# Splitting the last transposed-token high/low conversion into column pieces, and a shorter TensorE warm-up

A Trainium2 kernel in raw Bass, reviewed for correctness before it was run.

## The reference

~~~python
import numpy as np
import jax
import jax.numpy as jnp
def _softmax(x, axis=-1):
    return jax.nn.softmax(x, axis=axis)
def _gelu(x):
    return jax.nn.gelu(x, approximate=True)
def _silu(x):
    return jax.nn.silu(x)
def _sigmoid(x):
    return jax.nn.sigmoid(x)
def _layernorm(x, axis=-1, eps=1e-05):
    m = jnp.mean(x, axis=axis, keepdims=True)
    v = jnp.var(x, axis=axis, keepdims=True)
    return (x - m) / jnp.sqrt(v + eps)
def _scatter_add(tgt, idx, src, axis=0):
    return tgt.at[idx].add(src)
def _segment_sum(src, seg, n):
    return jax.ops.segment_sum(src, seg, n)
kernel_name = 'mk_adaln_ffn_d1_seqx_r8_1f7107'
def setup_inputs(seed: int=0):
    np.random.seed(seed)
    _w = jnp.asarray
    def _rec_inputs():
        import jax
        import jax.numpy as jnp
        _rk = jax.random.key(seed)
        x = -7.109e-05 + 0.9999 * jax.random.normal(jax.random.fold_in(_rk, 1), (32, 32, 256), jnp.float32)
        _lenS = 32 - jax.random.randint(jax.random.fold_in(_rk, 7), (32,), 0, max(1, 32 // 4) + 1, jnp.int32)
        _lenS2 = 32 - jax.random.randint(jax.random.fold_in(_rk, 8), (32,), 0, max(1, 32 // 4) + 1, jnp.int32)
        itok_B_1_198 = jax.random.randint(jax.random.fold_in(_rk, 11), (32,), 1, 199, jnp.int32)
        return (x, itok_B_1_198)
    x, itok_B_1_198 = _rec_inputs()
    def _L0_cond_setup():
        import jax, jax.numpy as jnp
        import numpy as np
        B, C, T = (128, 32, 256)
        S, D = (200, 32)
        key = jax.random.key(seed)
        k1, k2, k3 = jax.random.split(key, 3)
        x = jax.random.normal(k1, (B, C, T), dtype=jnp.float32)
        conditions = jax.random.randint(k2, (B,), 0, S, dtype=jnp.int64)
        weights = jax.random.normal(k3, (S, C, D), dtype=jnp.float32) / jnp.sqrt(jnp.float32(C))
        return {'x': x, 'conditions': conditions, 'weights': weights}
    _L0_cond_all = _L0_cond_setup()
    _L0_cond_in = {k: v for k, v in _L0_cond_all.items() if k in ('weights',)}
    del _L0_cond_all
    def _L0_ffn_setup():
        import jax, jax.numpy as jnp
        import numpy as np
        from jax import lax
        DIM = 256
        E = 8
        K = 2
        RANK = 32
        CAP_FACTOR = 1.25
        def gelu(x):
            return jax.nn.gelu(x, approximate=False)
        def _moe_forward(x, gate_w, w1, b1, w2, b2, wd, wu, sw1, sb1, sw2, sb2, swd, swu):
            B, S, D = x.shape
            T = B * S
            cap = max(1, int(T * CAP_FACTOR / E))
            xt = x.reshape(T, D)
            logits = xt @ gate_w
            probs_full = jax.nn.softmax(logits, axis=-1)
            top_p, top_i = lax.top_k(probs_full, K)
            out = jnp.zeros_like(xt)
            for k in range(K):
                e = top_i[:, k]
                w = top_p[:, k]
                onehot = jax.nn.one_hot(e, E, dtype=jnp.int32)
                pos_all = jnp.cumsum(onehot, axis=0) - 1
                pos = jnp.take_along_axis(pos_all, e[:, None], axis=1)[:, 0]
                keep = pos < cap
                pos_c = jnp.where(keep, pos, cap)
                buf = jnp.zeros((E, cap, D), x.dtype).at[e, pos_c].set(xt * keep[:, None].astype(x.dtype), mode='drop')
                h = gelu(jnp.einsum('ecd,edf->ecf', buf, w1) + b1[:, None, :])
                y = jnp.einsum('ecf,efd->ecd', h, w2) + b2[:, None, :]
                a = jnp.einsum('ecr,erd->ecd', gelu(jnp.einsum('ecd,edr->ecr', buf, wd)), wu)
                y = y + a
                tok = y[e, jnp.minimum(pos_c, cap - 1)]
                out = out + tok * keep[:, None].astype(x.dtype) * w[:, None]
            sh = gelu(xt @ sw1 + sb1) @ sw2 + sb2
            sh = sh + gelu(xt @ swd) @ swu
            out = out + 0.2 * sh
            return out.reshape(B, S, D)
        key = jax.random.key(seed)
        ks = jax.random.split(key, 16)
        s = 0.02
        d, h = (DIM, 4 * DIM)
        inp = {'x': jax.random.normal(ks[0], (4, 256, d), dtype=jnp.float32), 'gate_w': jax.random.normal(ks[1], (d, E), dtype=jnp.float32) * s, 'w1': jax.random.normal(ks[2], (E, d, h), dtype=jnp.float32) * s, 'b1': jnp.zeros((E, h), dtype=jnp.float32), 'w2': jax.random.normal(ks[3], (E, h, d), dtype=jnp.float32) * s, 'b2': jnp.zeros((E, d), dtype=jnp.float32), 'wd': jax.random.normal(ks[4], (E, d, RANK), dtype=jnp.float32) * s, 'wu': jax.random.normal(ks[5], (E, RANK, d), dtype=jnp.float32) * s, 'sw1': jax.random.normal(ks[6], (d, h), dtype=jnp.float32) * s, 'sb1': jnp.zeros((h,), dtype=jnp.float32), 'sw2': jax.random.normal(ks[7], (h, d), dtype=jnp.float32) * s, 'sb2': jnp.zeros((d,), dtype=jnp.float32), 'swd': jax.random.normal(ks[8], (d, RANK), dtype=jnp.float32) * s, 'swu': jax.random.normal(ks[9], (RANK, d), dtype=jnp.float32) * s}
        return inp
    _L0_ffn_all = _L0_ffn_setup()
    _L0_ffn_in = {k: v for k, v in _L0_ffn_all.items() if k in ('gate_w', 'w1', 'b1', 'w2', 'b2', 'wd', 'wu', 'sw1', 'sb1', 'sw2', 'sb2', 'swd', 'swu')}
    del _L0_ffn_all
    return {'x': x, 'itok_B_1_198': itok_B_1_198, 'L0_cond_weights': _L0_cond_in['weights'], 'L0_ffn_gate_w': _L0_ffn_in['gate_w'], 'L0_ffn_w1': _L0_ffn_in['w1'], 'L0_ffn_b1': _L0_ffn_in['b1'], 'L0_ffn_w2': _L0_ffn_in['w2'], 'L0_ffn_b2': _L0_ffn_in['b2'], 'L0_ffn_wd': _L0_ffn_in['wd'], 'L0_ffn_wu': _L0_ffn_in['wu'], 'L0_ffn_sw1': _L0_ffn_in['sw1'], 'L0_ffn_sb1': _L0_ffn_in['sb1'], 'L0_ffn_sw2': _L0_ffn_in['sw2'], 'L0_ffn_sb2': _L0_ffn_in['sb2'], 'L0_ffn_swd': _L0_ffn_in['swd'], 'L0_ffn_swu': _L0_ffn_in['swu']}
def reference(x, itok_B_1_198, L0_cond_weights, L0_ffn_gate_w, L0_ffn_w1, L0_ffn_b1, L0_ffn_w2, L0_ffn_b2, L0_ffn_wd, L0_ffn_wu, L0_ffn_sw1, L0_ffn_sb1, L0_ffn_sw2, L0_ffn_sb2, L0_ffn_swd, L0_ffn_swu):
    import jax
    import jax.numpy as jnp
    def _L0_cond_ref(x, conditions, weights):
        import jax, jax.numpy as jnp
        import numpy as np
        B, C, T = (128, 32, 256)
        S, D = (200, 32)
        w = weights[conditions]
        return jnp.einsum('bct,bcd->bdt', x, w)
    def _L0_ffn_ref(x, gate_w, w1, b1, w2, b2, wd, wu, sw1, sb1, sw2, sb2, swd, swu):
        import jax, jax.numpy as jnp
        import numpy as np
        from jax import lax
        DIM = 256
        E = 8
        K = 2
        RANK = 32
        CAP_FACTOR = 1.25
        def gelu(x):
            return jax.nn.gelu(x, approximate=False)
        def _moe_forward(x, gate_w, w1, b1, w2, b2, wd, wu, sw1, sb1, sw2, sb2, swd, swu):
            B, S, D = x.shape
            T = B * S
            cap = max(1, int(T * CAP_FACTOR / E))
            xt = x.reshape(T, D)
            logits = xt @ gate_w
            probs_full = jax.nn.softmax(logits, axis=-1)
            top_p, top_i = lax.top_k(probs_full, K)
            out = jnp.zeros_like(xt)
            for k in range(K):
                e = top_i[:, k]
                w = top_p[:, k]
                onehot = jax.nn.one_hot(e, E, dtype=jnp.int32)
                pos_all = jnp.cumsum(onehot, axis=0) - 1
                pos = jnp.take_along_axis(pos_all, e[:, None], axis=1)[:, 0]
                keep = pos < cap
                pos_c = jnp.where(keep, pos, cap)
                buf = jnp.zeros((E, cap, D), x.dtype).at[e, pos_c].set(xt * keep[:, None].astype(x.dtype), mode='drop')
                h = gelu(jnp.einsum('ecd,edf->ecf', buf, w1) + b1[:, None, :])
                y = jnp.einsum('ecf,efd->ecd', h, w2) + b2[:, None, :]
                a = jnp.einsum('ecr,erd->ecd', gelu(jnp.einsum('ecd,edr->ecr', buf, wd)), wu)
                y = y + a
                tok = y[e, jnp.minimum(pos_c, cap - 1)]
                out = out + tok * keep[:, None].astype(x.dtype) * w[:, None]
            sh = gelu(xt @ sw1 + sb1) @ sw2 + sb2
            sh = sh + gelu(xt @ swd) @ swu
            out = out + 0.2 * sh
            return out.reshape(B, S, D)
        return _moe_forward(x, gate_w, w1, b1, w2, b2, wd, wu, sw1, sb1, sw2, sb2, swd, swu)
    x = x + _L0_ffn_ref(_L0_cond_ref(x, itok_B_1_198, L0_cond_weights), L0_ffn_gate_w, L0_ffn_w1, L0_ffn_b1, L0_ffn_w2, L0_ffn_b2, L0_ffn_wd, L0_ffn_wu, L0_ffn_sw1, L0_ffn_sb1, L0_ffn_sw2, L0_ffn_sb2, L0_ffn_swd, L0_ffn_swu)
    return x
_drawn_inputs = setup_inputs
def setup_inputs(seed=0):
    import zlib
    import numpy as np
    out = dict(_drawn_inputs(seed))
    spreads = {'L0_ffn_b1': (0.0, 0.8),
     'L0_ffn_b2': (0.0, 0.318),
     'L0_ffn_sb1': (0.0, 0.8),
     'L0_ffn_sb2': (0.0, 0.374)}
    factors = {'L0_ffn_wd': 8.0, 'L0_ffn_wu': 8.0, 'L0_ffn_swd': 8.0, 'L0_ffn_swu': 8.0}
    for name, (base, spread) in spreads.items():
        noise = np.random.default_rng([zlib.crc32(name.encode()), seed]).standard_normal(out[name].shape)
        drawn = base * np.exp(spread * noise) if base else spread * noise
        out[name] = jnp.asarray(drawn.astype(out[name].dtype))
    for name, factor in factors.items():
        out[name] = (out[name] * factor).astype(out[name].dtype)
    return out
~~~

## The kernel before

This version passed the check below.

Parts that the change does not touch are left out, as marked.

~~~python
from contextlib import ExitStack
import concourse.bass as bass
from concourse import mybir
F32 = mybir.dt.float32
F32R = mybir.dt.float32r
BF16 = mybir.dt.bfloat16
I32 = mybir.dt.int32
U32 = mybir.dt.uint32
ALU = mybir.AluOpType
ACT = mybir.ActivationFunctionType
AX_X = mybir.AxisListType.X
P = 128
B, C, D = 32, 32, 256
T = B * C
NT = T // P
SPT = P // C
E, K = 8, 2
H = 4 * D
RANK = 32
CAP = int(T * 1.25 / E)
SLOTS = K * CAP
SHARED_SCALE = 0.2
KD = D // P
NF = H // P
HT = NF + 1
HALF = T // 2
HTILES = HALF // P
QUARTER = HALF // 2
QTILES = QUARTER // P
EARLY = HTILES + QTILES
LAST = E + 2
ROW = D + 4
VALUES = 5
ST = (SLOTS + P - 1) // P
ST_ROWS = [min(P, SLOTS - s * P) for s in range(ST)]
LEAST = K * T // E
TILES = [ST] * (E - 1) + [LEAST // P]
SCATTERS = sum(TILES)
CHUNKS = 4
LATE_LO = 1
FC = H // CHUNKS
FT = NF // CHUNKS
FEW = 2 * P + P // 4
STEP = P // 8
COUNT_AT = 4
MAP_AT = 2
TOKENS_AFTER = (3, 4, 5, 6)
ROWS_FROM = E // 2
STEPS_AT = (2, 4)
SIZES = [FEW - STEP * sum(r >= s for s in STEPS_AT) for r in range(E)]
WARM_UP = 6
ON_DVE, ON_ACT, ON_POOL = ((1, 0), (1, 1)), ((0, 3), (0, 2), (1, 3)), ((0, 1), (0, 0), (1, 2))
OUT_OF_REACH = -1.0e30
PAST_END = float(1 << 20)
N_BIAS1, N_SBIAS1 = E * NF, NF
N_BIAS = N_BIAS1 + N_SBIAS1
LOW = 3 * RANK
LOW_GATE = LOW + 2 * E
def build(nc, x, itok, cond_w, gate_w, w1, b1, w2, b2, wd, wu, sw1, sb1, sw2, sb2, swd, swu, out, slot_rows, cond_rows):
    with ExitStack() as ctx:
        def sb(name, shape, dt=F32):
            return ctx.enter_context(nc.sbuf_tensor(name, shape, dt))
        def bank(name):
            return ctx.enter_context(nc.psum_tensor(name, [P, 512], F32))
        def sem(name):
            return ctx.enter_context(nc.semaphore(name))
        hid_ps = [bank(f"hid_ps{i}") for i in range(3)]
        y_ps = [bank(f"y_ps{i}") for i in range(2)]
        turn_ps = [bank(f"turn_ps{i}") for i in range(2)]
        row_ps = bank("row_ps")
        ident = sb("ident", [P, P])
        before = sb("before", [P, P], BF16)
        ones = sb("ones", [P, P], BF16)
        rank_of = sb("rank_of", [P, NT, E])
        used = sb("used", [P, K, E])
        used_by = sb("used_by", [P, E])
        count16 = sb("count16", [P, K, E])
        tie = sb("tie", [P, E])
        is_more = sb("is_more", [P, E, E])
        rank_at = sb("rank_at", [P, E])
        has_rank = sb("has_rank", [P, E, E])
# ... lines 82 to 129 left out
        base = sb("base", [P, NT, D])
        xct_h = sb("xct_h", [P, KD, T], F32R)
        xct_l = sb("xct_l", [P, KD, T], F32R)
        slot_in = [sb(f"slot_in{i}", [P, ST, D]) for i in range(2)]
        xs_h = sb("xs_h", [P, KD, SLOTS], F32R)
# ... lines 135 to 151 left out
        wu_s = [sb(f"wu_s{i}", [P, D], F32R) for i in range(2)]
        gelu_f = sb("gelu_f", [P, 3, HALF])
        scores = token_row[0:2 * E, :, :].rearrange("p t f -> p (t f)")[:, 0:T]
        xct_f = base[:, :, :].rearrange("p t f -> p (t f)").rearrange("p (k n) -> p k n", k=KD)
        cond_t = gelu_f[0:C, :, :].rearrange("p r n -> p (r n)")[:, 0:C * B]
        hid_h = sb("hid_h", [P, NF, HALF], F32R)
        hid_l = sb("hid_l", [P, NF, HALF], F32R)
        low_s = sb("low_s", [P, HALF], F32R)
        low_last = xct_h[:, 0, 0:QUARTER]
        itok_in = sem("itok_in")
        x_loaded = [sem(f"x_loaded{h}") for h in range(2)]
# ... lines 163 to 183 left out
        xct_made = sem("xct_made")
        xct_hi = sem("xct_hi")
        xct_lo = sem("xct_lo")
        xct_kept = sem("xct_kept")
        rows_made = sem("rows_made")
# ... lines 189 to 227 left out
        base_done = sem("base_done")
        sums_back = sem("sums_back")
        y_copied = sem("y_copied")
        y_turned = sem("y_turned")
        y_weighted = sem("y_weighted")
        slots_turned = sem("slots_turned")
        slots_hi = sem("slots_hi")
        slots_lo = sem("slots_lo")
        side_math = sem("side_math")
        sources_known = sem("sources_known")
        slots_sided = sem("slots_sided")
        x_v = x.rearrange("b c f -> (b c) f").rearrange("(t p) f -> p t f", p=P)
        out_v = out[0:T, :].rearrange("(t p) f -> p t f", p=P)
        spare_v = out[T:T + SLOTS, :].rearrange("(p j) f -> p j f", p=64)
        cond_v = cond_w.rearrange("s c d -> s (c d)")
        cond_dc = cond_g[:, :].rearrange("b (c d) -> b d c", c=C)
        diag_v = cond_t.rearrange("c (d t g) -> c g t d", d=C, g=SPT)
        sw1_v = sw1.rearrange("(k p) f -> p k f", p=P)
        swd_v = swd.rearrange("(k p) r -> p k r", p=P)
        sw2_v = sw2.rearrange("(t p) f -> p t f", p=P)
        x_rows = slot_rows.rearrange("a b -> (a b)")[0:T * D].rearrange("(t f) -> t f", f=D)
        x_rows_v = x_rows.rearrange("(t p) f -> p t f", p=P)
        w1_v = w1.rearrange("e (k p) f -> e p k f", p=P)
        w2_v = w2.rearrange("e (t p) f -> e p t f", p=P)
        wd_v = wd.rearrange("e (k p) r -> e p k r", p=P)
        def hid_count(u, j):
            return u * HT + (j + 1) - (1 if u == LAST else 0)
        def diag_part(half, g):
            d = slice(half * (C // 2), (half + 1) * (C // 2))
            return cond_diag[g * C:(g + 1) * C, :, g * C + d.start:g * C + d.stop], diag_v[:, g, :, d]
        def hid_before(v):
            return v * HT
        def wd_pair(v, par):
            if v > 0:
                return wd_h[par][:, :, :, :], wd_l[par][:, :, :, :]
            return [w[:, :, 0:LOW].rearrange("p k (g r) -> p k g r", g=3) for w in (low_gate_h, low_gate_l)]
        def made_count(u, j):
            if u == 1 and j == 0:
                return 2
            return hid_count(u, j) + (1 if u == 0 and j > 0 else 0)
        def hid_banks(u):
            if u == 0:
                six = [hid_ps[2], y_ps[1], y_ps[0], hid_ps[0], hid_ps[1], turn_ps[1]]
                return six + six[:HT - len(six)]
            if u == 1:
                return [row_ps] + [hid_ps[j % 3] for j in range(1, HT)]
            return turn_ps + hid_ps + turn_ps[:1] + hid_ps
        def hid_bank(u, j):
            return hid_banks(u)[j]
        def held_by(u, j):
            tiles = [i for i in range(1 if u == LAST else 0, j) if hid_banks(u)[i] is hid_banks(u)[j]]
            return tiles[-1] if tiles else None
        token_bank = [hid_bank(0, j) for j in TOKENS_AFTER]
        rows_bank = [y_ps[0], y_ps[1], row_ps]
        def rows_tiles(e):
            return [ST - 1] * (TILES[e] == ST) + list(range(ST - 1))
        TURNED_AT = 2
        def y_before(v):
            return EARLY + sum(KD if e < ROWS_FROM else TILES[e] for e in range(v - 2))
        block = ctx.enter_context(nc.Block())
        @block.sync
        def _(sp):
            at_rank = {}
            def load_first(v):
# ... lines 292 to 299 left out
                for g in range(3):
                    sp.dma_start(wu_raw[g * RANK:(g + 1) * RANK, :], wu[e] if v <= E else swu).then_inc(wu_in, 16)
                sp.dma_start(wu_raw[LOW:LOW + 2, :],
                             (b2[e] if v <= E else sb2).partition_broadcast(2)).then_inc(wu_in, 16)
                sp.wait_ge(w1_lo, v * CHUNKS)
                sp.dma_start(w1_raw[:, :, :], w1_v[e] if v <= E else sw1_v).then_inc(w1_in, 16)
            def load_second(v):
                sp.wait_ge(w2_lo, v * CHUNKS)
                sp.dma_start(w2_raw[:, :, :], w2_v[at_rank[v]] if v <= E else sw2_v).then_inc(w2_in, 16)
            sp.dma_start(itok_col[:, :], itok.rearrange("(b a) -> b a", a=1)).then_inc(itok_in, 16)
            sp.dma_start(x_in[:, 0:HTILES, :], x_v[:, 0:HTILES, :]).then_inc(x_loaded[0], 16)
# ... lines 311 to 321 left out
            for h in range(2):
                sp.wait_ge(rows_copied, (h + 1) * NT // 4)
                half = slice(h * HTILES, (h + 1) * HTILES)
                sp.dma_start(x_rows_v[:, half, :], token_row[:, half, :]).then_inc(x_rows_out[h], 16)
            load_first(1)
# ... lines 327 to 348 left out
        def _(pool):
# ... lines 350 to 400 left out
            def combine(e, par):
                pool.wait_ge(y_weighted, e * ST + 1)
                if e > 0:
                    pool.wait_ge(combined, e * (16 * ST))
                for i, s in enumerate(rows_tiles(e) if e >= ROWS_FROM else range(ST)):
                    n = ST_ROWS[s]
                    if i > 0:
# ... lines 408 to 414 left out
            pool.wait_ge(diag_zero, 1)
            for i, (half, g) in enumerate(ON_POOL):
                pool.wait_ge(cond_turned, half + 1)
                pool.tensor_copy(*diag_part(half, g)).then_inc(diag_pool, 1)
# ... lines 419 to 429 left out
            def rank_experts():
# ... lines 431 to 433 left out
                rank(pool.tensor_tensor(tie[:, :], count16[:, 0, :], count16[:, 1, :], ALU.add))
                rank(pool.tensor_tensor(tie[:, :], tie[:, :], col_of[:, 0, :], ALU.subtract))
                rank(pool.tensor_tensor(is_more[:, :, :], tie[:, :].unsqueeze(1).to_broadcast([P, E, E]),
                                        tie[:, :].unsqueeze(2).to_broadcast([P, E, E]), ALU.subtract))
                rank(pool.tensor_scalar(is_more[:, :, :], is_more[:, :, :], 0.0, None, ALU.is_gt))
                rank(pool.tensor_tensor(is_more[:, :, 0:4], is_more[:, :, 0:4], is_more[:, :, 4:8], ALU.add))
                rank(pool.tensor_tensor(is_more[:, :, 0:2], is_more[:, :, 0:2], is_more[:, :, 2:4], ALU.add))
                rank(pool.tensor_tensor(rank_at[:, :], is_more[:, :, 0], is_more[:, :, 1], ALU.add))
                rank(pool.tensor_tensor(has_rank[:, :, :], rank_at[:, :].unsqueeze(1).to_broadcast([P, E, E]),
                                        row_of[:, :, :], ALU.subtract))
                rank(pool.tensor_scalar(has_rank[:, :, :], has_rank[:, :, :], 0.0, None, ALU.is_equal))
                rank(pool.tensor_tensor(is_more[:, :, :], has_rank[:, :, :], col_of[:, :, :], ALU.mult))
# ... lines 446 to 448 left out
                pool.tensor_copy(order[:, :], tie[:, :]).then_inc(order_known, 1)
                for i, s in enumerate(STEPS_AT):
                    ins = pool.tensor_scalar(steps_down[:, i, :], rank_at[:, :], float(s), float(STEP), ALU.is_ge, ALU.mult)
                ins.then_inc(rank_ready, 1)
# ... lines 453 to 476 left out
        def _(act):
            act.dma_start(bias_rows[0:N_BIAS1, :], b1.rearrange("e (t p) -> (e t) p", p=P)).then_inc(biases_in, 16)
            act.dma_start(bias_rows[N_BIAS1:N_BIAS1 + N_SBIAS1, :],
                          sb1.rearrange("(t p) -> t p", p=P)).then_inc(biases_in, 16)
            def w1_chunk(v, par, c):
                if c == 0:
                    act.wait_ge(w1_in, 16 * (v + 1))
                act.activation(w1_h[par][:, :, c * FC:(c + 1) * FC], w1_raw[:, :, c * FC:(c + 1) * FC],
                               ACT.Copy).then_inc(w1_hi, 1)
            def w2_chunk(v, par, c):
                if c == 0:
                    act.wait_ge(w2_in, 16 * (v + 1))
                    if v >= 2:
                        act.wait_ge(y_made, y_before(v))
                act.activation(w2_h[par][:, c * FT:(c + 1) * FT, :], w2_raw[:, c * FT:(c + 1) * FT, :],
                               ACT.Copy).then_inc(w2_hi, 1)
            act.wait_ge(warm_set, 1)
            act.activation(warm_act[:, :], warm_act[:, :], ACT.Gelu)
            act.wait_ge(gate_in, 16)
            act.activation(low_gate_h[:, :, LOW:LOW + E], gate_raw[:, :, :], ACT.Copy).then_inc(gate_hi, 1)
            act.wait_ge(diag_zero, 1)
            for half, g in ON_ACT:
                act.wait_ge(cond_turned, half + 1)
                act.activation(*diag_part(half, g), ACT.Copy).then_inc(diag_act, 1)
            act.wait_ge(bias_turned, 1)
            act.activation(bias_t[:, :], row_ps[:, 0:N_BIAS], ACT.Copy).then_inc(bias_ready, 1)
            def xct_hi_half(h):
                for k in range(KD):
                    act.wait_ge(xct_made, h * KD + k + 1)
                    src = hid_ps[k] if h == 0 else turn_ps[k]
                    act.activation(xct_h[:, k, h * HALF:(h + 1) * HALF], src[:, :], ACT.Copy).then_inc(xct_hi, 1)
            def copy_rows(b):
                act.wait_ge(rows_made, b + 1)
                act.activation(token_row[:, 2 * b:2 * b + 2, :],
                               token_bank[b][:, :].rearrange("p (t f) -> p t f", t=2), ACT.Copy).then_inc(rows_copied, 1)
            def keep_xct(h):
                for k in range(KD):
                    act.wait_ge(xct_lo, h * KD + k + 1)
                    src = hid_ps[k] if h == 0 else turn_ps[k]
                    act.activation(xct_f[:, k, h * HALF:(h + 1) * HALF], src[:, :], ACT.Copy).then_inc(xct_kept, 1)
            xct_hi_half(0)
            xct_hi_half(1)
            for c in range(CHUNKS // 2):
                w1_chunk(0, 0, c)
            keep_xct(1)
            def gelu_tile(u, j, n, bias):
                act.wait_ge(hid_made, made_count(u, j))
                if u == 1 and j == 0:
                    act.wait_ge(y_made, HTILES)
                if u == 0 and j < 3:
                    pass
                else:
                    act.wait_ge(hid_split, hid_count(u, j) - 3)
                src = hid_bank(u, j)
                if j == 0:
                    act.activation(gelu_f[2 * RANK:3 * RANK, 0, 0:n], src[2 * RANK:3 * RANK, 0:n], ACT.Gelu)
                    act.activation(low_s[0:LOW, 0:n], src[0:LOW, 0:n], ACT.Gelu).then_inc(hid_gelu, 1)
                else:
                    act.activation(gelu_f[:, j % 3, 0:n], src[:, 0:n], ACT.Gelu, bias=bias(j - 1))
                    act.activation(hid_h[:, j - 1, 0:n], src[:, 0:n], ACT.Gelu, bias=bias(j - 1)).then_inc(hid_gelu, 1)
            def slots_hi_part():
                for k in range(KD):
                    act.activation(xs_h[:, k, :], turn_ps[k][:, 0:SLOTS], ACT.Copy).then_inc(slots_hi, 1)
            shared_bias = lambda f: bias_t[:, N_BIAS1 + f:N_BIAS1 + f + 1]
            for j in range(HT):
                gelu_tile(0, j, HALF, shared_bias)
                if j == 0:
                    keep_xct(0)
# ... lines 545 to 547 left out
                if j == COUNT_AT:
                    act.wait_ge(pos_made, 1)
                    act.activation(used_raw[:, :, :], turn_ps[0][:, NT * K * E:(NT + 1) * K * E].rearrange(
                        "p (k e) -> p k e", k=K), ACT.Copy).then_inc(used_copied, 1)
            for b in range(NT // 2):
                copy_rows(b)
            act.wait_ge(centred, 1)
            act.activation(expd[:, :, :], expd[:, :, :], ACT.Exp).then_inc(expd_made, 1)
            act.activation(warm_act[:, :], warm_act[:, :], ACT.Gelu)
            last_cols = slice(QUARTER, 2 * QUARTER)
            act.wait_ge(rows_made, NT // 2)
            act.activation(base[2 * RANK:LOW, NT - 1, :], row_ps[2 * RANK:LOW, last_cols], ACT.Gelu)
# ... lines 560 to 570 left out
            def period(e, par):
# ... lines 572 to 578 left out
                for c in range(CHUNKS):
                    w2_chunk(e + 2, par, c)
                for m in range(KD if e < ROWS_FROM else 0):
                    act.wait_ge(y_made, y_before(e + 2) + (m + 1))
                    act.activation(y_t[:, m, :], y_ps[m][:, 0:SLOTS], ACT.Copy).then_inc(y_copied, 1)
            for e in range(E):
                period(e, e % 2)
# ... lines 586 to 588 left out
        def _(dve):
# ... lines 590 to 598 left out
            def w1_chunk(c, par, v):
                dve.wait_ge(w1_hi, v * CHUNKS + c + 1)
                cols = slice(c * FC, (c + 1) * FC)
                dve.tensor_tensor(w1_l[par][:, :, cols], w1_raw[:, :, cols], w1_h[par][:, :, cols].bitcast(F32),
                                  ALU.subtract).then_inc(w1_lo, 1)
            def w2_chunk(c, par, v):
                dve.wait_ge(w2_hi, v * CHUNKS + c + 1)
                rows = slice(c * FT, (c + 1) * FT)
                dve.tensor_tensor(w2_l[par][:, rows, :], w2_raw[:, rows, :], w2_h[par][:, rows, :].bitcast(F32),
                                  ALU.subtract).then_inc(w2_lo, 1)
            def wd_part(par, v):
                dve.wait_ge(wd_hi, v + 1)
                hi, lo = wd_pair(v, par)
                dve.tensor_tensor(lo, wd_raw[:, :, :].unsqueeze(2).to_broadcast([P, KD, 3, RANK]), hi.bitcast(F32),
                                  ALU.subtract).then_inc(wd_lo, 1)
            def wu_part(par, v):
                dve.wait_ge(wu_hi, v + 1)
                dve.wait_ge(low_ready, 2)
                dve.scalar_tensor_tensor(out=wu_s[par][:, :], in0=wu_s[par][:, :].bitcast(F32), scalar=less_high[:, 0:1],
                                         in1=wu_raw[:, :], op0=ALU.mult, op1=ALU.add).then_inc(wu_lo, 1)
            def split_tile(u, j, n):
                dve.wait_ge(hid_gelu, hid_count(u, j))
                if j == 0:
                    lo = slice(2 * RANK, 3 * RANK)
                    dve.tensor_tensor(low_s[lo, 0:n], gelu_f[lo, 0, 0:n], low_s[lo, 0:n].bitcast(F32),
                                      ALU.subtract).then_inc(hid_split, 1)
                else:
                    dve.tensor_tensor(hid_l[:, j - 1, 0:n], gelu_f[:, j % 3, 0:n], hid_h[:, j - 1, 0:n].bitcast(F32),
                                      ALU.subtract).then_inc(hid_split, 1)
            dve.wait_ge(cond_in, 16)
            for half in range(2):
                d = slice(half * (C // 2), (half + 1) * (C // 2))
                dve.transpose(cond_t[:, d.start * B:d.stop * B], cond_dc[:, d, :]).then_inc(cond_turned, 1)
            dve.wait_ge(cond_turned, 2)
            for half, g in ON_DVE:
                dve.tensor_copy(*diag_part(half, g)).then_inc(diag_dve, 1)
            dve.wait_ge(gate_in, 16)
            dve.wait_ge(gate_hi, 1)
            dve.memset(low_gate_l[:, :, LOW:LOW_GATE].bitcast(F32), 0.0)
            dve.tensor_tensor(low_gate_h[:, :, LOW + E:LOW_GATE], gate_raw[:, :, :],
                              low_gate_h[:, :, LOW:LOW + E].bitcast(F32), ALU.subtract).then_inc(gate_lo, 1)
            wd_part(0, 0)
            def xct_lo_half(h):
                for k in range(KD):
                    dve.wait_ge(xct_hi, h * KD + k + 1)
                    src = hid_ps[k] if h == 0 else turn_ps[k]
                    cols = slice(h * HALF, (h + 1) * HALF)
                    dve.tensor_tensor(xct_l[:, k, cols], src[:, :], xct_h[:, k, cols].bitcast(F32),
                                      ALU.subtract).then_inc(xct_lo, 1)
            def copy_scores(h):
                dve.wait_ge(hid_made, made_count(h, 0))
                dve.tensor_copy(scores[:, h * HALF:(h + 1) * HALF], hid_bank(h, 0)[LOW:LOW_GATE, :]).then_inc(scores_copied, 1)
            xct_lo_half(0)
            xct_lo_half(1)
            w1_chunk(0, 0, 0)
            copy_scores(0)
            copy_scores(1)
            w1_chunk(1, 0, 0)
            split_tile(0, 0, HALF)
            steps = [0]
            def step(ins):
                steps[0] += 1
                ins.then_inc(route, 1)
                dve.wait_ge(route, steps[0])
            def over_e(ap):
                return ap.unsqueeze(2).to_broadcast([P, NT, E])
            dve.wait_ge(logits_made, 1)
            step(dve.tensor_reduce(logits[:, :, :], turn_ps[0][:, 0:NT * 2 * E].rearrange(
                "p (t part e) -> p t e part", t=NT, part=2), AX_X, ALU.add))
            def choose(k):
                scores_k = logits if k == 0 else second
                if k == 0:
                    dve.wait_ge(consts, 12)
                else:
                    step(dve.scalar_tensor_tensor(out=second[:, :, :], in0=chosen[:, :, 0, :], scalar=OUT_OF_REACH,
                                                  in1=logits[:, :, :], op0=ALU.mult, op1=ALU.add))
                step(dve.tensor_reduce(top[k][:, :], scores_k[:, :, :], AX_X, ALU.max))
                step(dve.tensor_tensor(is_top[:, :, :], scores_k[:, :, :], over_e(top[k][:, :]), ALU.is_equal))
                step(dve.tensor_tensor(is_top[:, :, :], is_top[:, :, :], rank_of[:, :, :], ALU.mult))
                step(dve.tensor_reduce(best[:, :], is_top[:, :, :], AX_X, ALU.max))
                step(dve.tensor_tensor(chosen[:, :, k, :], rank_of[:, :, :], over_e(best[:, :]), ALU.is_equal))
            def centre():
                dve.tensor_tensor(expd[:, :, 0:E], logits[:, :, :], over_e(top[0][:, :]), ALU.subtract)
                dve.tensor_tensor(expd[:, :, E], top[1][:, :], top[0][:, :], ALU.subtract).then_inc(centred, 1)
            def make_values():
                dve.wait_ge(expd_made, 1)
# ... lines 685 to 687 left out
                step(dve.tensor_copy(values[:, :, :, 2], weight[:, :, :]))
                step(dve.tensor_tensor(weight_rest[:, :, :], weight[:, :, :], values[:, :, :, 2], ALU.subtract))
                step(dve.tensor_copy(values[:, :, :, 3], weight_rest[:, :, :]))
                step(dve.tensor_tensor(values[:, :, :, 4], weight_rest[:, :, :], values[:, :, :, 3], ALU.subtract))
            def place_tokens():
                dve.wait_ge(pos_made, 1)
# ... lines 694 to 767 left out
            def slots_lo_part(e):
                for k in range(KD):
                    dve.wait_ge(slots_hi, e * KD + (k + 1))
                    dve.tensor_tensor(xs_l[:, k, :], turn_ps[k][:, 0:SLOTS], xs_h[:, k, :].bitcast(F32),
                                      ALU.subtract).then_inc(slots_lo, 1)
            def weigh_rows(e, par):
                if e > 0:
                    dve.wait_ge(combined, e * (16 * ST))
                dve.wait_ge(slots_sided, 1)
                for s in range(ST):
                    n = ST_ROWS[s]
                    dve.wait_ge(y_turned, e * ST + (1 if s == 0 else ST))
                    src = y_ps[0][0:n, 0:D] if s == 0 else row_ps[0:n, (s - 1) * D:s * D]
                    dve.tensor_scalar(y_row[0:n, s, :], src, slot_w[0:n, e, s:s + 1], None,
                                      ALU.mult).then_inc(y_weighted, 1)
            def weigh_made(e):
                dve.wait_ge(combined, e * (16 * ST))
                dve.wait_ge(slots_sided, 1)
                for i, s in enumerate(rows_tiles(e)):
                    n = ST_ROWS[s]
                    dve.wait_ge(y_made, y_before(e + 2) + (i + 1))
# ... lines 789 to 793 left out
            w1_chunk(2, 0, 0)
            split_tile(0, 1, HALF)
            split_tile(0, 2, HALF)
            w1_chunk(3, 0, 0)
            split_tile(0, 3, HALF)
            centre()
            split_tile(0, 4, HALF)
            split_tile(0, 5, HALF)
            wu_part(0, 0)
            for j in range(6, HT):
                split_tile(0, j, HALF)
                if j < HT - 1:
                    w2_chunk(j - 6, 0, 0)
# ... lines 807 to 835 left out
            def low_of_last():
                dve.wait_ge(low_last_gelu, 1)
                lo = slice(2 * RANK, LOW)
                dve.tensor_tensor(low_last[lo, :], base[lo, NT - 1, :], low_last[lo, :].bitcast(F32),
                                  ALU.subtract).then_inc(low_last_made, 1)
                dve.memset(low_last[LOW:P, :].bitcast(F32), 0.0).then_inc(low_ready, 1)
                dve.wait_ge(low_ready, 3)
                dve.memset(low_last[LOW:LOW + 2, :].bitcast(F32), 1.0).then_inc(low_last_made, 1)
            def period(e, par, rows=True):
                for j in range(HT):
# ... lines 846 to 850 left out
                    if rows and j == 3:
                        if e - 1 < ROWS_FROM:
                            weigh_rows(e - 1, 1 - par)
                        else:
                            weigh_made(e - 1)
                    if rows and 2 <= j < LATE_LO + 2:
# ... lines 857 to 860 left out
                        if e + 2 <= E:
                            wd_part(par, e + 2)
                        wu_part(par, e + 2)
                        if e < E - 1:
                            slots_lo_part(e + 1)
                for c in range(CHUNKS - LATE_LO):
                    w2_chunk(c, par, e + 2)
            period(0, 0, rows=False)
            for e in range(1, E):
                period(e, e % 2)
            def last_row(t):
                dve.wait_ge(y_made, y_before(LAST) + (t - EARLY + 1))
                dve.wait_ge(sums_back, 16)
                dve.scalar_tensor_tensor(out=base[:, t, :], in0=y_ps[t % 2][:, 0:D], scalar=SHARED_SCALE,
                                         in1=base[:, t, :], op0=ALU.mult, op1=ALU.add).then_inc(base_done, 1)
            weigh_made(E - 1)
            for j in range(1, HT):
                split_tile(LAST, j, QUARTER)
                if j == 2:
                    w2_chunk(CHUNKS - 1, 1, E + 1)
            for t in range(EARLY, NT):
                last_row(t)
        @block.tensor
        def _(pe):
            def three(out_ap, l_h, l_l, r_h, r_l, start, stop):
                pe.matmul(out_ap, l_h, r_h, start=start, stop=False)
                pe.matmul(out_ap, l_h, r_l, start=False, stop=False)
                return pe.matmul(out_ap, l_l, r_h, start=False, stop=stop)
            pe.wait_ge(consts, 1)
            with pe.Fori(0, WARM_UP) as _:
                for _ in range(16):
                    pe.matmul(y_ps[0][:, 0:P], ones[:, :], ones[:, :], start=True, stop=True)
            pe.wait_ge(ident_made, 2)
            pe.wait_ge(biases_in, 32)
            pe.transpose(row_ps[:, 0:N_BIAS], bias_rows[0:N_BIAS, :], ident[0:N_BIAS, 0:N_BIAS]).then_inc(bias_turned, 1)
            for h in range(2):
                pe.wait_ge(diag_dve, len(ON_DVE))
                pe.wait_ge(diag_act, len(ON_ACT))
                pe.wait_ge(diag_pool, len(ON_POOL))
                pe.wait_ge(x_loaded[h], 16)
                for k in range(KD):
                    dst = hid_ps[k] if h == 0 else turn_ps[k]
                    for t in range(HTILES):
                        ins = pe.matmul(dst[:, t * P:(t + 1) * P], x_in[:, h * HTILES + t, k * P:(k + 1) * P],
                                        cond_diag[:, h * HTILES + t, :], start=True, stop=True)
                    ins.then_inc(xct_made, 1)
            def make_rows(b):
                pe.wait_ge(xct_kept, 2 * KD)
                pe.wait_ge(hid_gelu, hid_count(0, TOKENS_AFTER[b]))
                for t in (2 * b, 2 * b + 1):
                    for k in range(KD):
                        ins = pe.transpose(token_bank[b][:, (t % 2) * D + k * P:(t % 2) * D + (k + 1) * P],
                                           xct_f[:, k, t * P:(t + 1) * P], ident[:, :])
                ins.then_inc(rows_made, 1)
            def gate_tokens():
                pe.wait_ge(scores_copied, 2)
                pe.wait_ge(xct_kept, 1)
                for t in range(NT):
                    ins = pe.transpose(turn_ps[0][:, t * 2 * E:(t + 1) * 2 * E], scores[:, t * P:(t + 1) * P],
                                       ident[0:2 * E, 0:2 * E])
                ins.then_inc(logits_made, 1)
            pe.wait_ge(bias_ready, 1)
            def count_before():
# ... lines 924 to 931 left out
                ins.then_inc(pos_made, 1)
            def hidden(u, j, par, v, x_h, x_l, cols, n):
                if j > 0 and (j - 1) % FT == 0:
                    pe.wait_ge(w1_lo, v * CHUNKS + ((j - 1) // FT + 1))
                if j == 0:
                    pe.wait_ge(wd_lo, v + 1)
                if u < 2 and j == 0:
                    pe.wait_ge(gate_lo, 1)
                    pe.wait_ge(xct_lo, (u + 1) * KD)
                elif held_by(u, j) is not None:
                    pe.wait_ge(hid_gelu, hid_count(u, held_by(u, j)))
                elif u == 1:
                    pe.wait_ge(hid_gelu, hid_count(0, HT - 1))
                m = P if j > 0 else LOW if u > 1 else LOW_GATE
                dst = hid_bank(u, j)[0:m, 0:n]
                for k in range(KD):
                    if j == 0 and u < 2:
                        l_h, l_l = low_gate_h[:, k, :], low_gate_l[:, k, :]
                    elif j == 0:
                        l_h, l_l = (w[:, k, :, :].rearrange("p g r -> p (g r)") for w in (wd_h[par], wd_l[par]))
                    else:
                        l_h, l_l = (w[:, k, (j - 1) * P:j * P] for w in (w1_h[par], w1_l[par]))
                    ins = three(dst, l_h, l_l, x_h[:, k, cols], x_l[:, k, cols], k == 0, k == KD - 1)
                ins.then_inc(hid_made, 1)
            def shared_out(h, t):
# ... lines 957 to 964 left out
                dst = y_ps[n % 2][:, 0:D]
                cols = slice(t * P, (t + 1) * P)
                pe.matmul(dst, low_s[:, cols], wu_s[0][:, :], start=True, stop=False)
                for f in range(NF):
                    if n == 0 and f % FT == 0:
                        pe.wait_ge(w2_lo, f // FT + 1)
                    if t == 0:
                        pe.wait_ge(hid_split, h * HT + (f + 2))
                    ins = three(dst, hid_h[:, f, cols], hid_l[:, f, cols], w2_h[0][:, f, :], w2_l[0][:, f, :],
                                False, f == NF - 1)
                ins.then_inc(y_made, 1)
            def expert_out(e, m, par, size):
                v = e + 1
                if m == 0:
                    pe.wait_ge(w2_lo, v * CHUNKS + CHUNKS)
                    pe.wait_ge(wu_lo, v + 1)
                    if e == 0:
                        pe.wait_ge(base_done, EARLY)
                    else:
                        pe.wait_ge(y_weighted, e * ST)
                dst = y_ps[m][:, 0:size]
                cols = slice(m * P, (m + 1) * P)
                pe.wait_ge(hid_split, hid_count(e + 2, 0))
                pe.matmul(dst, wu_s[par][:, cols], low_s[:, 0:size], start=True, stop=False)
                for f in range(NF):
                    if m == 0:
                        pe.wait_ge(hid_split, hid_count(e + 2, f + 1))
                    ins = three(dst, w2_h[par][:, f, cols], w2_l[par][:, f, cols], hid_h[:, f, 0:size],
                                hid_l[:, f, 0:size], False, f == NF - 1)
                ins.then_inc(y_made, 1)
            def rows_out(e, par, size):
# ... lines 996 to 1004 left out
                for s in tiles:
                    n = min(P, size - s * P)
                    dst = rows_bank[s][0:n, 0:D]
                    cols = slice(s * P, s * P + n)
                    pe.matmul(dst, low_s[:, cols], wu_s[par][:, :], start=True, stop=False)
                    for f in range(NF):
                        if s == tiles[0]:
                            pe.wait_ge(hid_split, hid_count(e + 2, f + 1))
                        ins = three(dst, hid_h[:, f, cols], hid_l[:, f, cols], w2_h[par][:, f, :], w2_l[par][:, f, :],
                                    False, f == NF - 1)
                    ins.then_inc(y_made, 1)
            def turn_slots(e, par, tiles):
                pe.wait_ge(slots_in[par], 16 * sum(TILES[par:e + 1:2]))
                if e == 0:
                    pe.wait_ge(consts, 12)
                    pe.wait_ge(slots_sided, 1)
                else:
                    pe.wait_ge(slots_lo, e * KD)
                for k in range(KD):
# ... lines 1024 to 1029 left out
            def turn_results(e):
# ... lines 1031 to 1033 left out
                for m in range(KD):
                    if m > 0:
                        pe.wait_ge(y_copied, e * KD + (m + 1))
                    for s in range(ST):
                        n = ST_ROWS[s]
                        dst = (y_ps[0][0:n, m * P:(m + 1) * P] if s == 0
                               else row_ps[0:n, (s - 1) * D + m * P:(s - 1) * D + (m + 1) * P])
                        ins = pe.transpose(dst, y_t[:, m, s * P:s * P + n], ident[:, :])
                        if m == KD - 1:
# ... lines 1043 to 1116 left out
_INS = ["x", "itok_B_1_198", "L0_cond_weights", "L0_ffn_gate_w", "L0_ffn_w1", "L0_ffn_b1", "L0_ffn_w2", "L0_ffn_b2",
        "L0_ffn_wd", "L0_ffn_wu", "L0_ffn_sw1", "L0_ffn_sb1", "L0_ffn_sw2", "L0_ffn_sb2", "L0_ffn_swd", "L0_ffn_swu"]
def kernel(**inputs):
# ... lines 1120 to 1124 left out
    for name in _INS:
        a = np.ascontiguousarray(inputs[name])
        arrays[f"in_{name}"] = a
        args.append(nc.dram_tensor(f"in_{name}", a.shape, mybir.dt.from_np(a.dtype), kind="ExternalInput").ap())
    out = nc.dram_tensor("out_rows", (T + SLOTS, D), F32, kind="ExternalOutput").ap()
    slot_rows = nc.dram_tensor("slot_rows", (E * SLOTS, ROW), F32, kind="Internal").ap()
    cond_rows = nc.dram_tensor("cond_rows", (B, C * C), F32, kind="Internal").ap()
# ... lines 1132 to 1135 left out
~~~

## The change

The change shortens the path from the last conditioned, transposed tokens to the first hidden matmuls. The final bank (second token half, last feature block) is converted in two column pieces, so VectorE can form the low part of the first piece while ScalarE still rounds the second. `xct_hi` counts each piece and `xct_lo` still counts once per bank, so later waits keep their numbers. The warm-up loop drops from 6×16 to 5×15 matmuls so that it ends nearer to when the real work is ready.

~~~diff
--- before.py
+++ after.py
@@ -47,9 +47,9 @@
 TOKENS_AFTER = (3, 4, 5, 6)
 ROWS_FROM = E // 2
 STEPS_AT = (2, 4)
 SIZES = [FEW - STEP * sum(r >= s for s in STEPS_AT) for r in range(E)]
-WARM_UP = 6
+WARM_UP = 5
 ON_DVE, ON_ACT, ON_POOL = ((1, 0), (1, 1)), ((0, 3), (0, 2), (1, 3)), ((0, 1), (0, 0), (1, 2))
 OUT_OF_REACH = -1.0e30
 PAST_END = float(1 << 20)
 N_BIAS1, N_SBIAS1 = E * NF, NF
@@ -254,8 +254,11 @@
             return u * HT + (j + 1) - (1 if u == LAST else 0)
         def diag_part(half, g):
             d = slice(half * (C // 2), (half + 1) * (C // 2))
             return cond_diag[g * C:(g + 1) * C, :, g * C + d.start:g * C + d.stop], diag_v[:, g, :, d]
+        def xct_pieces(h, k):
+            pieces = 2 if (h, k) == (1, KD - 1) else 1
+            return [slice(i * HALF // pieces, (i + 1) * HALF // pieces) for i in range(pieces)]
         def hid_before(v):
             return v * HT
         def wd_pair(v, par):
             if v > 0:
@@ -503,9 +506,11 @@
             def xct_hi_half(h):
                 for k in range(KD):
                     act.wait_ge(xct_made, h * KD + k + 1)
                     src = hid_ps[k] if h == 0 else turn_ps[k]
-                    act.activation(xct_h[:, k, h * HALF:(h + 1) * HALF], src[:, :], ACT.Copy).then_inc(xct_hi, 1)
+                    for c in xct_pieces(h, k):
+                        act.activation(xct_h[:, k, h * HALF + c.start:h * HALF + c.stop], src[:, c],
+                                       ACT.Copy).then_inc(xct_hi, 1)
             def copy_rows(b):
                 act.wait_ge(rows_made, b + 1)
                 act.activation(token_row[:, 2 * b:2 * b + 2, :],
                                token_bank[b][:, :].rearrange("p (t f) -> p t f", t=2), ACT.Copy).then_inc(rows_copied, 1)
@@ -639,13 +644,15 @@
                               low_gate_h[:, :, LOW:LOW + E].bitcast(F32), ALU.subtract).then_inc(gate_lo, 1)
             wd_part(0, 0)
             def xct_lo_half(h):
                 for k in range(KD):
-                    dve.wait_ge(xct_hi, h * KD + k + 1)
                     src = hid_ps[k] if h == 0 else turn_ps[k]
-                    cols = slice(h * HALF, (h + 1) * HALF)
-                    dve.tensor_tensor(xct_l[:, k, cols], src[:, :], xct_h[:, k, cols].bitcast(F32),
-                                      ALU.subtract).then_inc(xct_lo, 1)
+                    for i, c in enumerate(xct_pieces(h, k)):
+                        dve.wait_ge(xct_hi, h * KD + k + i + 1)
+                        cols = slice(h * HALF + c.start, h * HALF + c.stop)
+                        ins = dve.tensor_tensor(xct_l[:, k, cols], src[:, c], xct_h[:, k, cols].bitcast(F32),
+                                                ALU.subtract)
+                    ins.then_inc(xct_lo, 1)
             def copy_scores(h):
                 dve.wait_ge(hid_made, made_count(h, 0))
                 dve.tensor_copy(scores[:, h * HALF:(h + 1) * HALF], hid_bank(h, 0)[LOW:LOW_GATE, :]).then_inc(scores_copied, 1)
             xct_lo_half(0)
@@ -887,9 +894,9 @@
                 pe.matmul(out_ap, l_h, r_l, start=False, stop=False)
                 return pe.matmul(out_ap, l_l, r_h, start=False, stop=stop)
             pe.wait_ge(consts, 1)
             with pe.Fori(0, WARM_UP) as _:
-                for _ in range(16):
+                for _ in range(15):
                     pe.matmul(y_ps[0][:, 0:P], ones[:, :], ones[:, :], start=True, stop=True)
             pe.wait_ge(ident_made, 2)
             pe.wait_ge(biases_in, 32)
             pe.transpose(row_ps[:, 0:N_BIAS], bias_rows[0:N_BIAS, :], ident[0:N_BIAS, 0:N_BIAS]).then_inc(bias_turned, 1)
~~~

## The check

The check is the build for the chip, then a run in the instruction-level simulator with its race detector on. The run must end, and the outputs must be finite and agree with the reference within bounds. The ways it can end:

A. it passes
B. a data race: two accesses to the same memory (SBUF, PSUM or DRAM) that nothing orders, a PSUM bank conflict among them
C. a semaphore race: a wait that different increments can meet, or an increment or clear that is not ordered with a wait and can change what the wait sees
D. deadlock or hang: instructions wait on each other for ever, whether the build finds the cycle, the simulator stops, or the run times out
E. NaN or inf turns up in an output or on the way
F. wrong values: finite, but they differ from the reference by more than the check allows
G. a read of memory that was never written or still holds another tile's data, or an access out of bounds
H. the build refuses the kernel: no space, an operand or instruction that the hardware rules do not allow, or a check of the builder such as low-precision accumulation
I. the chip stops the program with an error

## The review, before the run

**Semaphore counts.** `xct_pieces(h, k)` gives two slices only for (1, 1), because `KD` is 2. ScalarE therefore raises `xct_hi` to 1, 2, 3 for the whole banks, then to 4 and 5 for the halves. VectorE waits for `h * KD + k + i + 1`: 1, 2, 3, then 4 and 5. Each wait names one increment from one in-order engine, so no other increment can satisfy it. No other use of `xct_hi` is visible.

**`xct_lo`.** `ins.then_inc(xct_lo, 1)` sits outside the piece loop, so the total is still 4. TensorE's `pe.wait_ge(xct_lo, (u + 1) * KD)` and ScalarE's wait in `keep_xct` keep their meaning. The first VectorE piece has no increment of its own. The later in-order one covers it, as already happens in `centre()` and in the `low_gate_l` memset before `gate_lo`.

**SBUF ranges.** For (1, 1) the slices are 0:256 and 256:512, which map to columns 512:768 and 768:1024 of `xct_h` and `xct_l`. VectorE reads exactly the piece ScalarE has signalled. ScalarE's second write touches other columns, so there is no byte overlap and no unwritten read. Dtypes and bitcasts are unchanged, and the values are the same elementwise results.

**Warm-up.** 75 matmuls replace 96, all into `y_ps[0][:, 0:P]` with start and stop set. No semaphore counts them. Later writes to that bank come from the same engine. This is timing only.

**PSUM, the doubtful place.** `src` for (1, 1) is `turn_ps[1]`, one whole 2 KiB bank. Before the change ScalarE read all 512 columns, signalled, and only then did VectorE read the bank. `keep_xct` came back to it only after `act.wait_ge(xct_lo, h * KD + k + 1)`.

Now ScalarE reads `src[:, 0:256]`, raises `xct_hi` to 4, and goes straight on to `src[:, 256:512]`. VectorE is released at 4 and reads `src[:, 0:256]`. Nothing orders ScalarE's second read against VectorE's first. Both cover all 128 partitions, hence the same bank and all four quadrants.

Disjoint columns do not help. The Trainium skill's page "PSUM — Partial Sum Buffer" says two engines may not access one bank and quadrant together, and counts a ScalarE read against a VectorE read as a collision even at different columns.

The overlap is likely in time as well as formally possible. ScalarE's second piece starts when the first ends, and 256 fp32 columns cost hundreds of nanoseconds. VectorE needs only to have finished its k = 0 subtraction, which started while TensorE was still filling the k = 1 bank.

The rest of the kernel respects this rule:
- `keep_xct` waits on `xct_lo` although both sides only read PSUM, and it writes `xct_f`, which that VectorE step never touches.
- `weigh_rows` waits for all `ST` turns before reading `row_ps`.
- `copy_scores` runs beside the first Gelu on one bank, but reads partitions 96:112 while ScalarE reads 0:96, a different quadrant.

**What could still let it pass.** A detector that flags a bank conflict only when one access writes would accept this pair, since both are reads. No visible line shows a same-quadrant read pair left unordered in the passing version, so that question stays open.

**Other hazards closed.** TensorE reuses the `turn_ps` banks behind waits that follow `xct_lo` and `xct_kept`, both unchanged in count. There is no new tensor, no new wait cycle and no new instruction form.

The least trusted place is the pair `src[:, c]` on ScalarE and `src[:, c]` on VectorE for (1, 1).

Chances: A 0.41, B 0.53, C 0.01, D 0.01, E 0.005, F 0.01, G 0.005, H 0.01, I 0.01.
Forecast: B

## The result

The version failed with a data race.

~~~text
PsumBankConflict: PSUM bank conflict (core 0): DVE READ(turn_ps1) and the earlier Activation READ(turn_ps1) both use PSUM bank 6, partitions 0-31, and nothing orders them: the earlier instruction is Activation instruction #13 and engine DVE is only synchronized with Activation instructions through #12. Two engines may not access one 2048-byte PSUM bank within the same 32-partition quadrant at the same time, reads included and whether or not their bytes overlap (here partitions 0-127 on Activation and 0-127 on DVE): the bank is one single-ported RAM per partition and the hardware does not arbitrate. On trn2 the NEFF runs to completion and NRT reports TRAINIUM_NC_ERROR_TYPE_PSUM_COLLISION (NRT_EXEC_COMPLETED_WITH_ERR, code 1004), a colliding read can return corrupted data and a colliding Activation or DVE write is mostly dropped; measured for every pairing of a PE write, an Activation read or write and a DVE read or write in one block, clean across quadrants and across banks. Order the two with a semaphore wait, or put them on different banks. (neuron-cc's scheduler fences such pairs, in a pass concourse does not run; Tile serializes the accesses to each PSUM bank.)
Prior Instruction I-684 : ACT Activation out=[dt.float32r@xct_h_set+1792:[[2048, 128], [1, 256]]] in=[dt.float32@turn_ps1_set+256:[[512, 128], [1, 256]], 0, 1, 0] func=ActivationFunctionType.Copy  update:S[xct_hi]++1
Current Instruction I-1274 : DVE TensorTensor wait:S[xct_hi]>=4 out=[dt.float32r@xct_l_set+1536:[[2048, 128], [1, 256]]] in=[dt.float32@turn_ps1_set:[[512, 128], [1, 256]], dt.float32@xct_h_set+1536:[[2048, 128], [1, 256]]] op=AluOpType.subtract 
~~~

## The repair

A later version passed the same check. Against the failing version:

~~~diff
--- before.py
+++ after.py
@@ -249,21 +249,18 @@
         x_rows_v = x_rows.rearrange("(t p) f -> p t f", p=P)
         w1_v = w1.rearrange("e (k p) f -> e p k f", p=P)
         w2_v = w2.rearrange("e (t p) f -> e p t f", p=P)
         wd_v = wd.rearrange("e (k p) r -> e p k r", p=P)
         def hid_count(u, j):
             return u * HT + (j + 1) - (1 if u == LAST else 0)
         def diag_part(half, g):
             d = slice(half * (C // 2), (half + 1) * (C // 2))
             return cond_diag[g * C:(g + 1) * C, :, g * C + d.start:g * C + d.stop], diag_v[:, g, :, d]
-        def xct_pieces(h, k):
-            pieces = 2 if (h, k) == (1, KD - 1) else 1
-            return [slice(i * HALF // pieces, (i + 1) * HALF // pieces) for i in range(pieces)]
         def hid_before(v):
             return v * HT
         def wd_pair(v, par):
             if v > 0:
                 return wd_h[par][:, :, :, :], wd_l[par][:, :, :, :]
             return [w[:, :, 0:LOW].rearrange("p k (g r) -> p k g r", g=3) for w in (low_gate_h, low_gate_l)]
         def made_count(u, j):
             if u == 1 and j == 0:
                 return 2
@@ -501,21 +498,19 @@
             for half, g in ON_ACT:
                 act.wait_ge(cond_turned, half + 1)
                 act.activation(*diag_part(half, g), ACT.Copy).then_inc(diag_act, 1)
             act.wait_ge(bias_turned, 1)
             act.activation(bias_t[:, :], row_ps[:, 0:N_BIAS], ACT.Copy).then_inc(bias_ready, 1)
             def xct_hi_half(h):
                 for k in range(KD):
                     act.wait_ge(xct_made, h * KD + k + 1)
                     src = hid_ps[k] if h == 0 else turn_ps[k]
-                    for c in xct_pieces(h, k):
-                        act.activation(xct_h[:, k, h * HALF + c.start:h * HALF + c.stop], src[:, c],
-                                       ACT.Copy).then_inc(xct_hi, 1)
+                    act.activation(xct_h[:, k, h * HALF:(h + 1) * HALF], src[:, :], ACT.Copy).then_inc(xct_hi, 1)
             def copy_rows(b):
                 act.wait_ge(rows_made, b + 1)
                 act.activation(token_row[:, 2 * b:2 * b + 2, :],
                                token_bank[b][:, :].rearrange("p (t f) -> p t f", t=2), ACT.Copy).then_inc(rows_copied, 1)
             def keep_xct(h):
                 for k in range(KD):
                     act.wait_ge(xct_lo, h * KD + k + 1)
                     src = hid_ps[k] if h == 0 else turn_ps[k]
                     act.activation(xct_f[:, k, h * HALF:(h + 1) * HALF], src[:, :], ACT.Copy).then_inc(xct_kept, 1)
@@ -639,25 +634,23 @@
                 dve.tensor_copy(*diag_part(half, g)).then_inc(diag_dve, 1)
             dve.wait_ge(gate_in, 16)
             dve.wait_ge(gate_hi, 1)
             dve.memset(low_gate_l[:, :, LOW:LOW_GATE].bitcast(F32), 0.0)
             dve.tensor_tensor(low_gate_h[:, :, LOW + E:LOW_GATE], gate_raw[:, :, :],
                               low_gate_h[:, :, LOW:LOW + E].bitcast(F32), ALU.subtract).then_inc(gate_lo, 1)
             wd_part(0, 0)
             def xct_lo_half(h):
                 for k in range(KD):
+                    dve.wait_ge(xct_hi, h * KD + k + 1)
                     src = hid_ps[k] if h == 0 else turn_ps[k]
-                    for i, c in enumerate(xct_pieces(h, k)):
-                        dve.wait_ge(xct_hi, h * KD + k + i + 1)
-                        cols = slice(h * HALF + c.start, h * HALF + c.stop)
-                        ins = dve.tensor_tensor(xct_l[:, k, cols], src[:, c], xct_h[:, k, cols].bitcast(F32),
-                                                ALU.subtract)
-                    ins.then_inc(xct_lo, 1)
+                    cols = slice(h * HALF, (h + 1) * HALF)
+                    dve.tensor_tensor(xct_l[:, k, cols], src[:, :], xct_h[:, k, cols].bitcast(F32),
+                                      ALU.subtract).then_inc(xct_lo, 1)
             def copy_scores(h):
                 dve.wait_ge(hid_made, made_count(h, 0))
                 dve.tensor_copy(scores[:, h * HALF:(h + 1) * HALF], hid_bank(h, 0)[LOW:LOW_GATE, :]).then_inc(scores_copied, 1)
             xct_lo_half(0)
             xct_lo_half(1)
             w1_chunk(0, 0, 0)
             copy_scores(0)
             copy_scores(1)
             w1_chunk(1, 0, 0)
~~~

## Which parts matter

Each of these was run through the same check:

- only the part of the repair at lines 510 to 512 (from `for c in xct_pieces(h, k):`) of the failing version: deadlocked ("DeadlockException: Deadlock detected! / simulate(): machine quiescent with 47 timeline(s) still parked — deadlock: /   core 0 I-1275: parked on SemWait { wait: SyncWait { sync_type: semaphore, id: 127, ant_name: Some("xct_hi"), wait_mode: sem_ge_imm, wait_value: Some(5), wait_reg: None }, receive_overhead_ns: 7 }")
- only the part of the repair at lines 648 to 654 (from `src = hid_ps[k] if h == 0 else turn_ps[k]`) of the failing version: failed with a data race, as before
- the repair without its part at lines 258 to 260 (from `def xct_pieces(h, k):`) of the failing version: passed the check

## Why

**The fault.** `xct_pieces(1, 1)` cuts the last conversion into columns 0:256 and 256:512 of `turn_ps[1]`. A column cut leaves both pieces in one 2 KiB bank and on all 128 partitions. The change hands the first piece to VectorE while ScalarE still has the second to read.

ScalarE is in order and raises `xct_hi` once for each piece:

- (0,0), (0,1) and (1,0) bring it to 1, 2 and 3.
- The first piece of (1,1) brings it to 4.
- The second piece brings it to 5.

VectorE runs `dve.wait_ge(xct_hi, h * KD + k + i + 1)`. For (1,1) with i = 0 that is 2 + 1 + 0 + 1 = 4. Count 4 shows that ScalarE's first piece has finished and says nothing of the second. ScalarE waits for nothing between its two pieces.

The tool's offsets name the same pair. A partition of `xct_h` holds KD·T = 2048 elements, so k = 1, h = 1 starts at 1024 + 512 = 1536.

- I-684 writes `xct_h_set+1792` and reads `turn_ps1_set+256`. That is ScalarE's second piece.
- I-1274 has `wait:S[xct_hi]>=4`, and reads `turn_ps1_set` and `xct_h_set+1536`. That is VectorE's first piece.

The message says VectorE is synchronised with Activation through #12, while the unordered read is #13. This fits two consecutive pieces of which only the first is waited for. No bytes overlap and neither side writes the bank. The conflict is the bank and quadrant alone, which the message states as "reads included and whether or not their bytes overlap".

**The repair.** It returns both engines to one whole-bank step. ScalarE copies `src[:, :]` and raises `xct_hi` to 4. VectorE waits for 4 and then reads. Once 4 is seen, ScalarE has no read of that bank left until `keep_xct`, which waits on `xct_lo`. This is a real cure, and it gives up the intended overlap.

The runs of parts show that the two loops must change together:

- With ScalarE's part alone, `xct_hi` stops at 4. I-1275 stays parked with `wait_value: Some(5)`, for an increment that no longer exists.
- With VectorE's part alone, the wait is again 4 while ScalarE still works in pieces, and the run fails with a data race as before. By the code, VectorE would then also read the second half of `xct_h` without waiting for its write. That run's full message is not printed.
- Leaving the helper `xct_pieces` in place passes, so deleting it is only tidying.

`WARM_UP = 5` and `range(15)` stay in the repaired version, which passes. They have nothing to do with the fault.

**Smaller repair, not run.** Making VectorE wait for 5 before its first piece would order the two reads, but it also removes the overlap. Putting the pieces in different banks or different quadrants could keep the overlap, also not run.

**Not settled.** No run shows how far the two reads overlap in time, or whether the outputs would have been wrong.

## On a chip

Yes, if the two reads overlap in time, which nothing in the code prevents. The Trainium skill's page "PSUM — Partial Sum Buffer" measured a ScalarE read against a VectorE read on one bank and quadrant, disjoint columns included: the run completes with error 1004, and colliding reads mostly return wrong data. That these two reads would overlap on a chip was not run.

## The review in hindsight

The forecast B was right, and for the tool's reason. The deciding step was to go beyond byte ranges: "Nothing orders ScalarE's second read against VectorE's first. Both cover all 128 partitions, hence the same bank and all four quadrants." It reached this after closing the semaphore counts and the SBUF slices, both of which are indeed sound in the failing version. Checking how other places avoid such a conflict, by waits or, in `copy_scores`, by different quadrants, supported the reading.

One supporting claim was not established. The review said VectorE's k = 0 subtraction "started while TensorE was still filling the k = 1 bank". That subtraction must wait for ScalarE's whole k = 0 copy, and no line or timing shows TensorE still busy by then. The claim was not needed, because the missing order is in the waits themselves.

The 0.41 left on A came from doubt whether the detector flags two reads. The tool's message answers that they count.

## What to carry to other kernels

When a PSUM evacuation is split so that a second engine can start early, check order by bank and 32-partition quadrant as well as by bytes. Two column pieces of one bank on the same quadrant, one read by ScalarE and one by VectorE with nothing to order them, still conflict, even though both only read. For each wait, ask which accesses to that bank the producing engine still has ahead of it once the count is reached. When a semaphore's increments per step change, change its producer and its waits together: here one half of the repair alone deadlocked and the other half still raced.
